# A change to a kernel

A Trainium2 kernel in raw Bass. Each change is traced through the code before it is run; then its result is given, and at the end why.

## The inputs

From the reference program:

~~~python
kernel_name = 'mk_xattn_ffn_d1_seqx_r8_e438d3'
~~~

The reference program's inputs, by name, type and shape:

~~~text
x: float32 [64, 64, 128]
ctx_1024: float32 [64, 64, 128]
mask_BxS2_ff1: float32 [64, 64]
L0_xattn_Wq: float32 [128, 128]
L0_xattn_bq: float32 [128]
L0_xattn_Wk: float32 [128, 128]
L0_xattn_bk: float32 [128]
L0_xattn_Wv: float32 [128, 128]
L0_xattn_bv: float32 [128]
L0_xattn_Wo: float32 [128, 128]
L0_xattn_bo: float32 [128]
L0_ffn_gate_w: float32 [128, 8]
L0_ffn_c_fc: float32 [8, 128, 512]
L0_ffn_fc_bias: float32 [8, 1, 512]
L0_ffn_c_proj: float32 [8, 512, 128]
L0_ffn_proj_bias: float32 [8, 1, 128]
~~~

## The kernel

This version passes the check below. Parts that the changes do not touch are left out, as marked.

~~~python
from contextlib import ExitStack
import concourse.bass as bass
import numpy as np
from concourse import mybir
F32 = mybir.dt.float32
BF16 = mybir.dt.bfloat16
I32 = mybir.dt.int32
U32 = mybir.dt.uint32
ALU = mybir.AluOpType
ACT = mybir.ActivationFunctionType
AX = mybir.AxisListType
P = 128
TG = 4
NOWHERE = 1.0e6
EPS = 1e-5
def wait_before(engine, sem, value, met):
    if not isinstance(value, int):
        value = engine.compute_val(value)
    engine.wait_ge(met, 1)
    engine.wait_ge(sem, value)
def wait_later(engine, sem, value):
    if not isinstance(value, int) or value > 0:
        engine.wait_ge(sem, value)
class Chain:
    def __init__(self, engine, sem, per, turn):
        self.engine, self.sem, self.per, self.base, self.k = engine, sem, per, turn * per, 0
    def step(self, instruction):
        self.k += 1
        instruction.then_inc(self.sem, 1)
        self.engine.wait_ge(self.sem, self.base + self.k)
    def mark(self, instruction):
        self.k += 1
        instruction.then_inc(self.sem, 1)
    def end(self):
        assert self.k == self.per, (self.k, self.per)
def xattn_moe(nc, x, ctx_in, mask, wq, bq, wk, bk, wv, bv, wo, bo, gate_w, c_fc, fc_bias, c_proj, proj_bias, out):
    B, S, D = x.shape
    E, _, HID = c_fc.shape
    N = B * S
    H, DH = 16, D // 16
    PAIRS = H // 2
    GROUPS = N // (TG * P)
    TILES = N // P
    BG = TG * P // S
    TOK = TG * P
    CAP = int(1.25 * N * 2 / E)
    J = CAP // P
    HC = HID // P
    LINE = 2 * N
    ROW = D + 3
    SCALE = float(np.float32(1.0) / np.sqrt(np.float32(DH)))
    LOOPS = (GROUPS - 2) // 2
    assert S == 64 and D == P and CAP == J * P and GROUPS % 2 == 0 and E == 8
    x_v = x.rearrange("b s d -> (b s) d").rearrange("(t p) d -> p t d", p=P)
# ... lines 55 to 63 stand in the diff
        def sem(name):
            return stack.enter_context(nc.semaphore(name))
        bank = [stack.enter_context(nc.psum_tensor(f"bank{i}", [P, 512], F32)) for i in range(8)]
        score_bank, pt_bank, r_bank, o_bank, misc_a, misc_b = bank[0:2], bank[2], bank[3], bank[4:6], bank[6], bank[7]
        ident = sb("ident", [P, P])
        mask_rows = sb("mask_rows", [P, B, S], BF16)
        three_ones = sb("three_ones", [P, P], BF16)
        before = sb("before", [P, P], BF16)
        all_ones = sb("all_ones", [P, P], BF16)
# ... lines 73 to 83 left out
        gate_s = sb("gate_s", [P, E])
        cols = sb("cols", [P, 3])
        q_scale = sb("q_scale", [P, 2])
        q_bias = sb("q_bias", [P, 2])
        bo_b = sb("bo_b", [P, D])
        out_bias = sb("out_bias", [P, D])
        mask_in = sb("mask_in", [B, S])
        mask_f = sb("mask_f", [B, 2, S])
        mask_p = sb("mask_p", [B, 3, S], BF16)
        fc_b = sb("fc_b", [P, E * HC])
        fc_e = [sb(f"fc_e{i}", [P, HC]) for i in range(2)]
        pj_b = sb("pj_b", [P, E, D])
        res = sb("res", [P, TILES, D])
        stats = sb("stats", [P, TILES, 6])
        ln = sb("ln", [P, 4, TILES])
        mean1, rstd1 = ln[:, 0, :], ln[:, 3, :]
        ctx_s = [sb(f"ctx_s{i}", [P, TG, D]) for i in range(2)]
        xn = [sb(f"xn{i}", [P, TG, D]) for i in range(2)]
# ... lines 102 to 105 left out
        k_blk = [sb(f"k_blk{i}", [P, PAIRS, TOK]) for i in range(2)]
        v_blk = [sb(f"v_blk{i}", [P, BG, TG, 2, 2 * DH]) for i in range(2)]
# ... lines 108 to 139 left out
        hT = sb("hT", [P, HC, CAP])
        y_s = [k_blk[0][:, 0:3, :].rearrange("p a b -> p (a b)")[:, 0:CAP].rearrange("p (j d) -> p j d", d=D),
               k_blk[0][:, 4:7, :].rearrange("p a b -> p (a b)")[:, 0:CAP].rearrange("p (j d) -> p j d", d=D)]
# ... lines 143 to 169 stand in the diff
            with engine.Fori(1, GROUPS // 2 - 1) as i:
                body(2 * i, i, 0, False, False)
                body(2 * i + 1, i, 1, False, False)
            body(GROUPS - 2, GROUPS // 2 - 1, 0, False, False)
            body(GROUPS - 1, GROUPS // 2 - 1, 1, False, True)
# ... lines 175 to 179 left out
                body(2 * i + 1, i, 1)
        block = stack.enter_context(nc.Block())
        @block.sync
# ... lines 183 to 188 stand in the diff
                    r = slice(2 * DH * pair, 2 * DH * (pair + 1))
                    sp.dma_start(k_blk[par][r, pair, :], kT[r, :]).then_inc(k_placed[par], 16)
            sp.dma_start(res[:, 0:TG, :], x_v[:, 0:TG, :]).then_inc(x_loaded0, 16)
            load_ctx(0, 0)
            for i, w in enumerate((wq, wk, wv, wo)):
# ... lines 194 to 217 stand in the diff
                sp.dma_start(pj_s[par][:, :, :], c_proj.rearrange("e (c p) d -> p e c d", p=P)[:, bass.ds(e, 1), :, :]
                             .rearrange("p e c d -> p (e c) d")).then_inc(pj_loaded[par], 16)
            def load_window(e, par):
                start = sp.value_load(start_i[0:1, bass.ds(e, 1)], min_val=0, max_val=E * LINE - CAP)
                sp.dma_start(xs[par][:, :, :].rearrange("p j r -> p (j r)"),
                             lines[bass.ds(start, CAP), :].rearrange("(p j) r -> p (j r)", p=P)).then_inc(xs_loaded[par], 16)
# ... lines 224 to 230 left out
            with sp.Fori(0, E // 2 - 1) as i:
                for par in range(2):
                    e = 2 * i + par
                    wait_before(sp, s["down_done"], J * (e + 1), s["consts_made"])
                    load_weights(e + 2, par)
# ... lines 236 to 254 stand in the diff
            pool.memset(ident[:, :], 0.0).then_inc(s["consts_made"], 1)
            pool.memset(before[:, :], 1.0).then_inc(s["consts_made"], 1)
            pool.wait_ge(s["consts_made"], 2)
            pool.affine_select(out=ident[:, :], in_=ident[:, :], compare_op=ALU.not_equal, fill=1.0, base=0,
                               pattern=[[-1, P]], channel_multiplier=1).then_inc(s["consts_made"], 1)
            pool.affine_select(out=before[:, :], in_=before[:, :], compare_op=ALU.is_gt, fill=0.0, base=0,
                               pattern=[[1, P]], channel_multiplier=-1).then_inc(s["consts_made"], 1)
# ... lines 262 to 265 left out
            def rstd(variance, half, out_, n, gate, done):
                pool.tensor_tensor(half, variance, eps_t[:, 0:n], ALU.add).then_inc(s["rstd1_half"], 1)
                pool.wait_ge(s["rstd1_half"], gate)
                pool.tensor_tensor(out_, half, half_t[:, 0:n], ALU.pow).then_inc(done, 1)
            def normalise1(g, par, loop=True):
                wait_later(pool, s["xT_done"], g - 1)
# ... lines 272 to 287 stand in the diff
            pool.iota(number[:, :], pattern=[[P, TILES]], base=0, channel_multiplier=1, allow_small_or_imprecise_dtypes=True)
            pool.iota(slot[:, :], pattern=[[1, J]], base=0, channel_multiplier=J, allow_small_or_imprecise_dtypes=True)
# ... lines 290 to 308 stand in the diff
                            bounds_check=E * LINE - 1, oob_is_err=False).then_inc(scattered[par], 16)
            def power2(g):
                pool.wait_ge(s["ln2_step"], LN2_STEPS * (g + 1))
                wait_later(pool, s["row_done"], g)
                pool.tensor_tensor(rstd2[:, 2, :], aggr2[:, :, 0], minus_t[:, :], ALU.mult)
                rstd(aggr2[:, :, 1], rstd2[:, 0, :], rstd2[:, 1, :], TG, g + 3, s["rstd2_half"])
# ... lines 315 to 354 stand in the diff
                act.wait_ge(s["cT_done"], g + 1)
                wait_later(act, s["v_done"], g)
                copy(cT[:, :], misc_a[:, :], s["cT_copied"])
            def copy_xT(g):
                act.wait_ge(s["xT_done"], g + 1)
                wait_later(act, s["q_done"], g)
# ... lines 361 to 393 left out
            def normalise2(g, half, par):
                act.wait_ge(s["rstd2_done"], g + 1)
                wait_later(act, scattered[par], 16 * 2 * TG * half)
                for t in range(TG):
                    last = act.activation(row[par][:, t, 0:D], res[:, bass.ds(g * TG + t, 1), :].rearrange("p a d -> p (a d)"),
                                          ACT.Identity, bias=rstd2[:, 3, t:t + 1], scale=rstd2[:, 1, t:t + 1])
                last.then_inc(s["row_done"], 1)
            def exp_gap(g):
                act.wait_ge(s["chosen_done"], g + 1)
# ... lines 403 to 427 stand in the diff
                    if b == 3 and not last:
                        copy_q(g + 1, 1 - par)
                    if b == 4 and not last:
# ... lines 431 to 439 stand in the diff
            groups(act, body)
            exp_gap(GROUPS - 2)
            copy_recipT(2 * GROUPS - 1, False)
# ... lines 443 to 454 left out
        def _(dve):
            v = nc.vector
            v.memset(mask_rows[:, :, :], 0.0).then_inc(s["setup"], 1)
            def ln1(t0, t1, turn):
# ... lines 459 to 465 left out
                ch.step(v.tensor_tensor(var, st[:, :, 2], st[:, :, 5], ALU.add))
                ch.step(v.tensor_scalar(var, var, 1.0 / D, None, ALU.mult))
                ch.step(v.tensor_tensor(var, var, tmp, ALU.add))
# ... lines 469 to 478 stand in the diff
            mch.step(v.tensor_copy(mask_p[:, 0, :], mask_f[:, 0, :]))
            mch.step(v.tensor_tensor(mask_f[:, 1, :], mask_f[:, 0, :], mask_p[:, 0, :], ALU.subtract))
# ... lines 481 to 513 stand in the diff
            def top_of(n, k):
                dve.wait_ge(s["scores_done"], n + 1)
                sc = score_bank[k % 2][:, :].rearrange("p (a k) -> p a k", k=S)
                v.reduce_max(top[:, k % 4, :], sc, AX.X).then_inc(s["top_done"], 1)
            def shift(n, k):
# ... lines 519 to 521 left out
                v.tensor_tensor(probs[k % 4][:, :, :], sc,
                                top[:, k % 4, :].rearrange("p (a b) -> p a b", b=1).to_broadcast([P, PAIRS, S]),
                                ALU.subtract).then_inc(s["shifted"], 1)
# ... lines 525 to 535 stand in the diff
                                half_rows[:, :, :].rearrange("p (b h) c -> p b (h c)", b=1).to_broadcast([P, PAIRS, 2 * DH]),
                                ALU.mult).then_inc(s["recip_done"], 1)
            def join_heads(quad, par, q2):
                dve.wait_ge(s["recipT_copied"], quad + 1)
                v.tensor_tensor(o_mul[:, :, :, :].rearrange("p b h q -> p (b h q)"), o_bank[q2][:, :], rT[:, :], ALU.mult).then_inc(s["o_step"], 1)
# ... lines 541 to 547 left out
                v.tensor_tensor(r, misc_b[:, :].rearrange("p (t d) -> p t d", t=TG), r, ALU.add).then_inc(s["res_done"], 1)
# ... lines 549 to 556 left out
            def choose(g):
                dve.wait_ge(s["logits_done"], g + 1)
                ch = Chain(dve, s["route_step"], ROUTE_STEPS, g)
                ch.mark(v.tensor_copy(logits[:, :, :].rearrange("p t e -> p (t e)"), misc_b[:, 0:TG * E]))
                wait_before(dve, s["route_step"], ch.base + 1, s["setup"])
                for t in range(TG):
                    ch.mark(v.max(best[:, t, :], logits[:, t, :]))
                wait_before(dve, s["route_step"], ch.base + 1 + TG, s["setup"])
                for t in range(TG):
                    ch.mark(v.max_index(best_at[:, t, :], best[:, t, :], logits[:, t, :]))
                dve.wait_ge(s["route_step"], ch.base + 1 + 2 * TG)
                wait_later(dve, s["ranks_done"], g)
                ch.step(v.tensor_tensor(chosen[:, :, :, :],
                                        best_at[:, :, 0:2].rearrange("p t (k a) -> p t k a", a=1).to_broadcast([P, TG, 2, E]),
                                        iota8[:, :].rearrange("p (a b e) -> p a b e", a=1, b=1).to_broadcast([P, TG, 2, E]), ALU.is_equal))
                v.tensor_tensor(gap[:, 0, :], best[:, :, 1], best[:, :, 0], ALU.subtract).then_inc(s["chosen_done"], 1)
                ch.mark(v.tensor_tensor(signed[:, :, :, :].rearrange("p t k e -> p t (k e)"), chosen[:, :, :, :].rearrange("p t k e -> p t (k e)"),
                                        sign[:, :, :].rearrange("p k e -> p (k e)").rearrange("p (a c) -> p a c", a=1).to_broadcast([P, TG, 2 * E]), ALU.mult))
                ch.end()
            def place_rows(g, half, par):
                dve.wait_ge(s["ranks_done"], g + 1)
# ... lines 578 to 589 stand in the diff
                v.tensor_copy(row[par][:, :, D + 2], number[:, bass.ds(g * TG, TG)])
                ch.mark(v.tensor_tensor(row[par][:, :, D + 1], row[par][:, :, D], gap[:, 1, :], ALU.mult))
                ch.end()
# ... lines 593 to 595 left out
            def body(g, half, par, first, last):
                for b in range(BG):
                    n = BG * g + b
# ... lines 599 to 619 stand in the diff
            choose(GROUPS - 1)
            place_rows(GROUPS - 1, 0, 1)
            wch = Chain(dve, s["window_step"], WINDOW_STEPS, 1)
# ... lines 623 to 630 left out
            def expert(e, half, par):
# ... lines 632 to 636 left out
                v.tensor_copy(fc_e[par][:, :], fc_b[:, bass.ds(e * HC, HC)]).then_inc(s["bias_done"], 1)
                for i in range(3):
                    copy_xsT(i)
# ... lines 640 to 654 stand in the diff
                    j0, j1 = 4 * i, min(4 * i + 4, J)
                    n = j1 - j0
                    dve.wait_ge(s["down_done"], J * e + j1)
                    v.tensor_tensor(y_s[par][:, j0:j1, :], bank[6 + i % 2][:, 0:n * D].rearrange("p (j d) -> p j d", j=n),
                                    pj_b[:, bass.ds(e, 1), :].to_broadcast([P, n, D]), ALU.add).then_inc(s["y_step"], 1)
# ... lines 660 to 673 stand in the diff
            def transposed(dst, src, done):
                for t in range(TG):
                    last = nc.tensor.transpose(dst[:, t * P:(t + 1) * P], src[:, t, 0:D], ident[:, :])
                last.then_inc(done, 1)
            def task_cT(g, par, ctx_count):
                pe.wait_ge(ctx_loaded[par], 16 * ctx_count)
                transposed(misc_a, ctx_s[par], s["cT_done"])
# ... lines 681 to 689 left out
            def task_v(g):
                pe.wait_ge(s["k_copied"], g + 1)
                w = wv_s.rearrange("p (j a c) -> p j a c", a=2, c=2 * DH)
                for b in range(BG):
                    for pp in range(2):
                        last = mm(misc_a[S * pp:S * (pp + 1), b * S:(b + 1) * S].rearrange("k (j c) -> k j c", j=TG),
                                  cT[:, b * S:(b + 1) * S], w[:, :, pp, :], start=True, stop=True)
                last.then_inc(s["v_done"], 1)
            def task_attn(g, par):
                pe.wait_ge(s["o_step"], 4 * (g + 1))
                for t in range(TG):
                    last = mm(misc_b[:, t * D:(t + 1) * D], oT[par][:, t * P:(t + 1) * P], wo_s, start=True, stop=True)
                last.then_inc(s["attn_done"], 1)
# ... lines 703 to 705 left out
            def task_logits(g):
                pe.wait_ge(s["x2T_copied"], g + 1)
                for t in range(TG):
                    for h in range(2):
                        last = mm(misc_b[S * h:S * (h + 1), t * E:(t + 1) * E], x2T[:, t * P + S * h:t * P + S * (h + 1)], gate_s[:, :],
                                  start=True, stop=True)
                last.then_inc(s["logits_done"], 1)
            def task_ranks(g):
                pe.wait_ge(s["route_step"], ROUTE_STEPS * (g + 1))
                c = 2 * E
                sg = signed[:, :, :, :].rearrange("p t k e -> p (t k e)")
                mm(misc_a[:, 0:TG * c], before[:, :], sg, start=True, stop=False, skip_group_check=True)
                for d in range(1, TG):
                    mm(misc_a[:, d * c:TG * c], all_ones[:, :], sg[:, 0:(TG - d) * c], start=False, stop=False, skip_group_check=True)
                for t in range(TG):
                    last = mm(misc_a[:, TG * c:(TG + 1) * c], all_ones[:, :], sg[:, t * c:(t + 1) * c],
                              start=False, stop=t == TG - 1, skip_group_check=True)
                last.then_inc(s["ranks_done"], 1)
            def scores(n, b, par):
                wait_later(pe, s["shifted"], n - 1)
                m = mask_rows[:, bass.ds(n, 1), :].to_broadcast([P, PAIRS, S])
                bank_ = score_bank[b % 2][:, :].rearrange("p (a k) -> p a k", k=S)
                mm(bank_, three_ones[:, :], m, start=True, stop=False)
                mm(bank_, q_blk[par][:, b, :, :].rearrange("p h q -> p (h q)"), k_blk[par][:, :, b * S:(b + 1) * S],
                   start=False, stop=True).then_inc(s["scores_done"], 1)
# ... lines 731 to 733 left out
            def transpose_probs(n, b, first):
# ... lines 735 to 737 left out
                for j in range(4):
                    last = nc.tensor.transpose(pt_bank[:, j * P:(j + 1) * P],
                                               probs[b % 4][:, 2 * j:2 * j + 2, :].rearrange("p a k -> p (a k)"), ident[:, :])
                last.then_inc(s["probsT_done"], 1)
            def heads(n, b, par, quad):
# ... lines 743 to 751 left out
                nc.tensor.transpose(r_bank[:, q * P:(q + 1) * P], recip_rows[b % 2][:, :, :, :].rearrange("p a h c -> p (a h c)"),
                                    ident[:, :]).then_inc(s["heads_done"], 1)
            pe.wait_ge(s["consts_made"], 5)
            task_xT(0, 0)
            task_cT(0, 0, 1)
            pe.wait_ge(s["w_loaded"], 16 * 4)
# ... lines 758 to 768 stand in the diff
                scores(n, n, 0)
            def body(g, half, par, first, last):
                nh, np_ = (half, 1) if par == 0 else (half + 1, 0)
                for b in range(BG):
# ... lines 773 to 780 left out
                    if b == 0:
                        if not first:
# ... lines 783 to 830 stand in the diff
                    last = nc.tensor.transpose(bank[4 + i % 2][:, (j - 4 * i) * P:(j - 4 * i + 1) * P], xs[par][:, j, 0:D], ident[:, :])
                last.then_inc(s["xsT_done"], 1)
            def expert(e, half, par):
                pe.wait_ge(xs_loaded[par], 16 * (half + 1))
# ... lines 835 to 850 left out
                for j in range(J):
# ... lines 852 to 857 left out
                    for c in range(HC):
                        last = mm(bank[6 + (j // 4) % 2][:, (j % 4) * D:(j % 4 + 1) * D], hT[:, c, j * P:(j + 1) * P], pj_s[par][:, c, :],
# ... lines 860 to 882 left out
~~~

## The check

Each version is built for the chip and then run in the instruction-level simulator with its race detector on. The run must end, and the outputs must be finite and agree with the reference within bounds. A version can fail by a data race, a semaphore race, a deadlock, NaN or inf, wrong values, a read of memory that it has not written, or a refusal by the build. The simulator fills memory that was never written with NaN and refuses most reads of bytes that still belong to an earlier tile.

## Change 1, to the kernel above

~~~diff
--- before.py
+++ after.py
@@ -55,9 +55,8 @@
     ctx_v = ctx_in.rearrange("b s d -> (b s) d").rearrange("(t p) d -> p t d", p=P)
     out_v = out.rearrange("b s d -> (b s) d").rearrange("(t p) d -> p t d", p=P)
     lines = nc.dram_tensor("lines", [E * LINE, ROW], F32, kind="Internal").ap()
-    table = nc.dram_tensor("table", [2 * N, D], F32, kind="Internal").ap()
     lines_fill = lines.rearrange("(e l) r -> e l r", e=E)[:, N:N + CAP, :].rearrange("e (p j) r -> p e (j r)", p=P)
-    table_v = table.rearrange("(k t p) d -> p k t d", k=2, p=P)
+    out_rows = out.rearrange("b s d -> (b s) d")
     with ExitStack() as stack:
         def sb(name, shape, dt=F32):
             return stack.enter_context(nc.sbuf_tensor(name, shape, dt))
@@ -143,27 +142,25 @@
         y_at = [sb(f"y_at{i}", [P, J], I32) for i in range(2)]
         slot_w = [sb(f"slot_w{i}", [P, J]) for i in range(2)]
         slot_t = sb("slot_t", [P, 4, J])
-        y_in = [k_blk[1][:, 2 * i:2 * i + 2, :].rearrange("p k (t d) -> p k t d", d=D) for i in range(4)]
         fill = xs[0]
-        names = """w_loaded small_loaded x_loaded0 x_loaded ctx_loaded0 ctx_loaded1 k_placed0 k_placed1 mask_placed
+        names = """w_loaded small_loaded x_loaded0 x_loaded ctx_loaded0 ctx_loaded1 k_placed0 k_placed1 mask_placed stats_done ones_made
             consts_made fill_made filled setup v_bias_done out_bias_done heads_made inverted ln1_step rstd1_half rstd1_done rstd2_half centred
-            xn_done xT_done cT_done k_done q_done v_done attn_done x2T_done logits_done ranks_done bias_done
+            xn_done xT_done cT_done k_done q_done v_done attn_done x2T_done logits_done ranks_done bias_done ffn_loaded keys_cleared0 keys_cleared1 values_cleared
             xT_copied cT_copied k_copied q_copied v_copied x2T_copied biased
             scores_done top_done shifted exp_done sum_step recip_done probsT_done probsT_copied
             heads_done recipT_copied o_step res_done ln2_step rstd2_done row_done
             route_step chosen_done gap_exp place_step scattered0 scattered1
             window_step start_done xs_loaded0 xs_loaded1 fc_loaded0 fc_loaded1 pj_loaded0 pj_loaded1
             xsT_done xsT_copied up_done gelu_done down_done slot_step y_done y_step y_scattered0 y_scattered1
-            y_loaded sum_done stored""".split()
+            stored""".split()
         s = {n: sem(n) for n in names}
         x_loaded0, ln1_step = s["x_loaded0"], s["ln1_step"]
         ctx_loaded, k_placed = [s["ctx_loaded0"], s["ctx_loaded1"]], [s["k_placed0"], s["k_placed1"]]
         scattered, xs_loaded = [s["scattered0"], s["scattered1"]], [s["xs_loaded0"], s["xs_loaded1"]]
         fc_loaded, pj_loaded = [s["fc_loaded0"], s["fc_loaded1"]], [s["pj_loaded0"], s["pj_loaded1"]]
         y_scattered = [s["y_scattered0"], s["y_scattered1"]]
-        in_loaded = [sem(f"y_loaded{i}") for i in range(4)]
         AHEAD = 2
-        LN1_STEPS, LN2_STEPS, ROUTE_STEPS, PLACE_STEPS, WINDOW_STEPS, SLOT_STEPS = 7, 8, 11, 7, 6, 7
+        LN1_STEPS, LN2_STEPS, ROUTE_STEPS, PLACE_STEPS, WINDOW_STEPS, SLOT_STEPS = 7, 8, 11, 7, 6, 6
         def groups(engine, body):
             body(0, 0, 0, True, False)
             body(1, 0, 1, False, False)
@@ -183,6 +180,9 @@
         def _(sp):
             def load_ctx(g, par):
                 sp.dma_start(ctx_s[par][:, :, :], ctx_v[:, bass.ds(g * TG, TG), :]).then_inc(ctx_loaded[par], 16)
+            def store_residual(g):
+                wait_before(sp, s["res_done"], g + 1, s["consts_made"])
+                sp.dma_start(out_v[:, bass.ds(g * TG, TG), :], res[:, bass.ds(g * TG, TG), :]).then_inc(s["stored"], 16)
             def place_keys(g, par):
                 wait_before(sp, s["k_copied"], g + 1, s["consts_made"])
                 for pair in range(PAIRS):
@@ -194,24 +194,26 @@
                 sp.dma_start(w_in[:, i, :], w).then_inc(s["w_loaded"], 16)
             sp.dma_start(res[:, TG:TILES, :], x_v[:, TG:TILES, :]).then_inc(s["x_loaded"], 16)
             load_ctx(1, 1)
-            sp.wait_ge(s["setup"], 2)
+            sp.dma_start(fc_b[:, :], fc_bias).then_inc(s["ffn_loaded"], 16)
+            sp.dma_start(pj_b[:, :, :], proj_bias.rearrange("e a d -> a e d").to_broadcast([P, E, D])).then_inc(s["ffn_loaded"], 16)
+            sp.wait_ge(s["setup"], 4)
             sp.wait_ge(s["consts_made"], 1)
             for i in range(3):
                 sp.dma_start(mask_rows[i:i + 1, :, :], mask_p[:, i, :]).then_inc(s["mask_placed"], 16)
-            sp.wait_ge(s["fill_made"], 4)
+            sp.wait_ge(s["keys_cleared0"], 1)
             place_keys(0, 0)
             def body(g, half, par, first, last):
-                if last:
-                    return
-                if not first:
-                    wait_before(sp, s["scores_done"], BG * g, s["consts_made"])
-                place_keys(g + 1, 1 - par)
-            def loads(g, half, par, first, last):
                 if not (last or first):
                     wait_before(sp, s["cT_done"], g, s["consts_made"])
                     load_ctx(g + 1, 1 - par)
-                body(g, half, par, first, last)
-            groups(sp, loads)
+                if not last:
+                    if not first:
+                        wait_before(sp, s["scores_done"], BG * g, s["consts_made"])
+                    place_keys(g + 1, 1 - par)
+                if not first:
+                    store_residual(g - 1)
+            groups(sp, body)
+            store_residual(GROUPS - 1)
             def load_weights(e, par):
                 sp.dma_start(fc_s[par][:, :], c_fc.rearrange("e d h -> d e h")[:, bass.ds(e, 1), :].rearrange("d e h -> d (e h)")
                              ).then_inc(fc_loaded[par], 16)
@@ -236,19 +238,6 @@
                     wait_before(sp, s["slot_step"], SLOT_STEPS * (e + 1), s["consts_made"])
                     wait_before(sp, s["xsT_done"], 3 * (e + 1), s["consts_made"])
                     load_window(e + 2, par)
-            for par in range(2):
-                sp.wait_ge(y_scattered[par], 16 * J * E // 2)
-            for g in range(GROUPS):
-                if g >= 4:
-                    sp.wait_ge(s["sum_done"], 2 * (g - 3))
-                for k in range(2):
-                    sp.dma_start(y_in[g % 4][:, k], table_v[:, k, g * TG:(g + 1) * TG, :]).then_inc(in_loaded[g % 4], 16)
-                if g >= 2:
-                    sp.wait_ge(s["sum_done"], 2 * (g - 1))
-                    sp.dma_start(out_v[:, (g - 2) * TG:(g - 1) * TG, :], res[:, (g - 2) * TG:(g - 1) * TG, :]).then_inc(s["stored"], 16)
-            for g in range(GROUPS, GROUPS + 2):
-                sp.wait_ge(s["sum_done"], 2 * (g - 1))
-                sp.dma_start(out_v[:, (g - 2) * TG:(g - 1) * TG, :], res[:, (g - 2) * TG:(g - 1) * TG, :]).then_inc(s["stored"], 16)
             sp.wait_ge(s["stored"], 16 * GROUPS)
         @block.gpsimd
         def _(pool):
@@ -272,16 +261,17 @@
                 x_g = res[:, bass.ds(g * TG, TG), :]
                 m, q = (a[:, bass.ds(g * TG, TG)].rearrange("p (t b) -> p t b", b=1).to_broadcast([P, TG, D]) for a in (mean1, rstd1))
                 pool.tensor_tensor(xn[par][:, :, :], x_g, m, ALU.subtract).then_inc(s["centred"], 1)
-                pool.wait_ge(s["centred"], g + 1)
+                pool.wait_ge(s["centred"], g)
                 pool.tensor_tensor(xn[par][:, :, :], xn[par][:, :, :], q, ALU.mult).then_inc(s["xn_done"], 1)
-            def bias_residual(g):
-                wait_before(pool, s["centred"], g + 1, s["consts_made"])
+            def bias_residual(g, read=False):
+                if not read:
+                    wait_before(pool, s["centred"], g, s["consts_made"])
                 r = res[:, bass.ds(g * TG, TG), :]
                 pool.tensor_tensor(r, r, out_bias[:, :].rearrange("p (a d) -> p a d", a=1).to_broadcast([P, TG, D]), ALU.add).then_inc(s["biased"], 1)
             pool.wait_ge(ln1_step, LN1_STEPS)
             rstd(ln[:, 1, 0:TG], ln[:, 2, 0:TG], ln[:, 3, 0:TG], TG, 1, s["rstd1_done"])
-            pool.wait_ge(s["rstd1_done"], 1)
-            normalise1(0, 0)
+            for i in range(2):
+                pool.memset(v_blk[i][:, :, :, :, :], 0.0).then_inc(s["values_cleared"], 1)
             pool.iota(iota8[:, :], pattern=[[1, E]], base=0, channel_multiplier=0, allow_small_or_imprecise_dtypes=True)
             pool.iota(next_row[:, :, :], pattern=[[1, 2], [LINE, E]], base=N - 1, channel_multiplier=0, allow_small_or_imprecise_dtypes=True)
             pool.iota(middle[:, :], pattern=[[LINE, E]], base=N, channel_multiplier=0, allow_small_or_imprecise_dtypes=True)
@@ -290,19 +280,20 @@
             pool.memset(all_ones[:, :], 1.0)
             pool.memset(sign[:, 0, :], -1.0)
             pool.memset(sign[:, 1, :], 1.0).then_inc(s["consts_made"], 1)
+            pool.memset(k_blk[1][:, :, :], 0.0).then_inc(s["keys_cleared1"], 1)
+            pool.memset(fill[:, :, :], 0.0).then_inc(s["fill_made"], 1)
+            pool.wait_ge(s["fill_made"], 1)
+            pool.memset(fill[:, :, D + 2:D + 3], NOWHERE).then_inc(s["fill_made"], 1)
             pool.wait_ge(ln1_step, 2 * LN1_STEPS)
             rstd(ln[:, 1, TG:TILES], ln[:, 2, TG:TILES], ln[:, 3, TG:TILES], TILES - TG, 2, s["rstd1_done"])
             pool.wait_ge(s["rstd1_done"], 2)
             normalise1(1, 1)
-            pool.wait_ge(s["fill_made"], 6)
+            pool.wait_ge(s["fill_made"], 2)
             for e in range(E):
                 pool.dma_start(lines_fill[:, e, :], fill[:, :, :].rearrange("p j r -> p (j r)")).then_inc(s["filled"], 16)
-            for k in range(2):
-                for t in range(0, TILES, 8):
-                    pool.dma_start(table_v[:, k, t:t + 8, :], fill[:, 0:8, 0:D]).then_inc(s["filled"], 16)
-            def route(g, half, par):
+            def route(g, half, par, tiles=range(TG)):
                 wait_before(pool, s["place_step"], PLACE_STEPS * (g + 1), s["consts_made"])
-                for t in range(TG):
+                for t in tiles:
                     for k in range(2):
                         pool.indirect_dma_start(
                             lines, bass.IndirectOffsetOnAxis(ap=rows_at[par][:, t, k:k + 1], axis=0), row[par][:, t, :], None,
@@ -315,40 +306,46 @@
                 pool.wait_ge(s["rstd2_half"], g + 1)
                 pool.tensor_tensor(rstd2[:, 3, :], rstd2[:, 1, :], rstd2[:, 2, :], ALU.mult).then_inc(s["rstd2_done"], 1)
             pool.wait_ge(s["out_bias_done"], 2)
-            bias_residual(0)
+            pool.wait_ge(s["xn_done"], 1)
+            bias_residual(0, True)
             bias_residual(1)
             def body(g, half, par, first, last):
-                if isinstance(g, int) and g == 1:
-                    pool.wait_ge(s["filled"], 16 * (E + 2 * TILES // 8))
-                if not isinstance(g, int) or g >= 2:
-                    route(g - 2, half - 1, par)
-                if not isinstance(g, int) or g + 2 < GROUPS:
+                if not (isinstance(g, int) and g + 2 >= GROUPS):
                     normalise1(g + 2, par)
                     bias_residual(g + 2)
+                if isinstance(g, int) and g == 1:
+                    pool.wait_ge(s["filled"], 16 * E)
+                if last:
+                    route(g - 2, half - 1, par)
                 if not first:
                     power2(g - 1)
+                if not (last or isinstance(g, int) and g < 2):
+                    route(g - 2, half - 1, par)
             groups(pool, body)
-            route(GROUPS - 2, 0, 0)
+            route(GROUPS - 2, 0, 0, range(0, TG // 2))
             power2(GROUPS - 1)
+            route(GROUPS - 2, 0, 0, range(TG // 2, TG))
             route(GROUPS - 1, 0, 1)
             def scatter(e, half, par):
                 pool.wait_ge(s["slot_step"], SLOT_STEPS * (e + 1))
+                wait_later(pool, y_scattered[1 - par], 16 * J * (half + par))
                 for j in range(J):
                     if j % 4 == 0:
                         wait_before(pool, s["y_done"], 3 * e + j // 4 + 1, s["consts_made"])
                     pool.indirect_dma_start(
-                        table, bass.IndirectOffsetOnAxis(ap=y_at[par][:, j:j + 1], axis=0), y_s[par][:, j, :], None,
-                        bounds_check=2 * N - 1, oob_is_err=False).then_inc(y_scattered[par], 16)
+                        out_rows, bass.IndirectOffsetOnAxis(ap=y_at[par][:, j:j + 1], axis=0), y_s[par][:, j, :], None,
+                        bounds_check=N - 1, oob_is_err=False, compute_op=ALU.add).then_inc(y_scattered[par], 16)
+            pool.wait_ge(s["stored"], 16 * GROUPS)
             experts(pool, scatter)
+            for par in range(2):
+                pool.wait_ge(y_scattered[par], 16 * J * E // 2)
         @block.scalar
         def _(act):
-            act.dma_start(gate_s[:, :], gate_w).then_inc(s["small_loaded"], 16)
-            act.dma_start(mask_in[:, :], mask).then_inc(s["small_loaded"], 16)
             for i, b_ in enumerate((bq, bk, bv)):
                 act.dma_start(cols[:, i:i + 1], b_.rearrange("(p a) -> p a", a=1)).then_inc(s["small_loaded"], 16)
+            act.dma_start(mask_in[:, :], mask).then_inc(s["small_loaded"], 16)
             act.dma_start(bo_b[:, :], bo.rearrange("(a d) -> a d", a=1).to_broadcast([P, D])).then_inc(s["small_loaded"], 16)
-            act.dma_start(fc_b[:, :], fc_bias).then_inc(s["small_loaded"], 16)
-            act.dma_start(pj_b[:, :, :], proj_bias.rearrange("e a d -> a e d").to_broadcast([P, E, D])).then_inc(s["small_loaded"], 16)
+            act.dma_start(gate_s[:, :], gate_w).then_inc(s["small_loaded"], 16)
             def copy(dst, src, done, **bias):
                 act.activation(dst, src, ACT.Identity, **bias).then_inc(done, 1)
             def copy_cT(g):
@@ -403,25 +400,25 @@
                 act.activation(gap[:, 1, :], gap[:, 0, :], ACT.Exp).then_inc(s["gap_exp"], 1)
             copy_xT(0)
             copy_cT(0)
-            act.wait_ge(s["small_loaded"], 16 * 8)
+            act.wait_ge(s["small_loaded"], 16 * 6)
             copy_k(0, 0, 0)
-            act.wait_ge(s["setup"], 4)
+            act.wait_ge(s["setup"], 3)
             copy_q(0, 0)
-            act.wait_ge(s["fill_made"], 6)
+            act.wait_ge(s["values_cleared"], 2)
             copy_v(0, 0)
             for n in range(AHEAD):
                 exp(n, n)
             def body(g, half, par, first, last):
                 for b in range(BG):
                     n = BG * g + b
-                    if b == 0 and (not isinstance(g, int) or g >= 2):
-                        exp_gap(g - 2)
                     copy_probsT(n, b, first)
                     if b == 1:
                         if not last:
                             copy_cT(g + 1)
                         if not first:
                             copy_recipT(2 * g - 1, False)
+                        if not (isinstance(g, int) and g < 2):
+                            exp_gap(g - 2)
                     if b == 2 and not last:
                         copy_xT(g + 1)
                         copy_k(g + 1, half if par == 0 else half + 1, 1 - par)
@@ -431,9 +428,9 @@
                         copy_v(g + 1, 1 - par)
                     if b == 5:
                         copy_recipT(2 * g, first)
-                        if not first:
-                            normalise2(g - 1, half if par == 1 else half - 1, 1 - par)
-                    if b == 6 and not first:
+                    if b == (5 if last else 6) and not first:
+                        normalise2(g - 1, half if par == 1 else half - 1, 1 - par)
+                    if b == (6 if last else 7) and not first:
                         copy_x2T(g - 1)
                     if not (last and b >= BG - AHEAD):
                         exp(n + AHEAD, b + AHEAD)
@@ -469,10 +466,22 @@
                 ch.end()
             dve.wait_ge(x_loaded0, 16)
             for t in range(TG):
-                v.bn_stats(stats[:, t, :], res[:, t, :]).then_inc(s["v_bias_done"], 1)
-            dve.wait_ge(s["v_bias_done"], TG)
+                v.bn_stats(stats[:, t, :], res[:, t, :]).then_inc(s["stats_done"], 1)
+            dve.wait_ge(s["stats_done"], TG)
             ln1(0, TG, 0)
-            dve.wait_ge(s["small_loaded"], 16 * 8)
+            v.memset(k_blk[0][:, 0:2, :], 0.0)
+            dve.wait_ge(s["rstd1_done"], 1)
+            for t in range(TG):
+                last = v.tensor_scalar(xn[0][:, t, :], res[:, t, :], mean1[:, t:t + 1], rstd1[:, t:t + 1], ALU.subtract, ALU.mult)
+            last.then_inc(s["xn_done"], 1)
+            v.memset(k_blk[0][:, 2:PAIRS, :], 0.0).then_inc(s["keys_cleared0"], 1)
+            dve.wait_ge(s["consts_made"], 5)
+            v.reduce_sum(q_scale[:, :], ident[:, :].rearrange("p (a h d) -> p h a d", h=2, d=DH), AX.XY).then_inc(s["out_bias_done"], 1)
+            dve.wait_ge(s["out_bias_done"], 1)
+            v.tensor_scalar(q_scale[:, :], q_scale[:, :], SCALE, None, ALU.mult).then_inc(s["setup"], 1)
+            dve.wait_ge(s["setup"], 2)
+            dve.wait_ge(s["small_loaded"], 16 * 6)
+            v.tensor_scalar(q_bias[:, :], q_scale[:, :], cols[:, 0:1], None, ALU.mult).then_inc(s["setup"], 1)
             mch = Chain(dve, s["window_step"], 6, 0)
             mch.step(v.tensor_scalar(mask_f[:, 0, :], mask_in[:, :], -1.0, 1.0, ALU.mult, ALU.add))
             mch.step(v.tensor_scalar(mask_f[:, 0, :], mask_f[:, 0, :], -1.0e30, None, ALU.mult))
@@ -481,33 +490,18 @@
             mch.step(v.tensor_copy(mask_p[:, 1, :], mask_f[:, 1, :]))
             mch.step(v.tensor_tensor(mask_f[:, 0, :], mask_f[:, 1, :], mask_p[:, 1, :], ALU.subtract))
             v.tensor_copy(mask_p[:, 2, :], mask_f[:, 0, :]).then_inc(s["setup"], 1)
-            dve.wait_ge(s["consts_made"], 5)
-            v.reduce_sum(q_scale[:, :], ident[:, :].rearrange("p (a h d) -> p h a d", h=2, d=DH), AX.XY).then_inc(s["out_bias_done"], 1)
-            dve.wait_ge(s["out_bias_done"], 1)
-            v.tensor_scalar(q_scale[:, :], q_scale[:, :], SCALE, None, ALU.mult).then_inc(s["setup"], 1)
-            dve.wait_ge(s["setup"], 3)
-            v.tensor_scalar(q_bias[:, :], q_scale[:, :], cols[:, 0:1], None, ALU.mult).then_inc(s["setup"], 1)
-            v.memset(three_ones[:, :], 0.0).then_inc(s["fill_made"], 1)
-            dve.wait_ge(s["fill_made"], 1)
-            v.memset(three_ones[0:3, :], 1.0).then_inc(s["fill_made"], 1)
-            v.memset(k_blk[0][:, :, :], 0.0).then_inc(s["fill_made"], 1)
-            v.memset(k_blk[1][:, :, :], 0.0).then_inc(s["fill_made"], 1)
-            for i in range(2):
-                v.memset(v_blk[i][:, :, :, :, :], 0.0)
+            v.memset(three_ones[:, :], 0.0).then_inc(s["ones_made"], 1)
+            dve.wait_ge(s["ones_made"], 1)
+            v.memset(three_ones[0:3, :], 1.0).then_inc(s["ones_made"], 1)
             v.memset(half_rows[:, :, :], 0.0).then_inc(s["heads_made"], 1)
             dve.wait_ge(s["heads_made"], 1)
             for h2 in range(2):
                 v.memset(half_rows[S * h2:S * (h2 + 1), h2, :], 1.0).then_inc(s["heads_made"], 1)
             dve.wait_ge(s["heads_made"], 3)
-            v.memset(fill[:, :, :], 0.0).then_inc(s["fill_made"], 1)
-            dve.wait_ge(s["fill_made"], 5)
-            v.memset(fill[:, :, D + 2:D + 3], NOWHERE).then_inc(s["fill_made"], 1)
             dve.wait_ge(s["x_loaded"], 16)
-            with dve.Fori(1, GROUPS) as g:
-                for t in range(TG):
-                    v.bn_stats(stats[:, bass.ds(g * TG + t, 1), :].rearrange("p a c -> p (a c)"),
-                               res[:, bass.ds(g * TG + t, 1), :].rearrange("p a d -> p (a d)")).then_inc(s["v_bias_done"], 1)
-            dve.wait_ge(s["v_bias_done"], TILES)
+            for t in range(TG, TILES):
+                v.bn_stats(stats[:, t, :], res[:, t, :]).then_inc(s["stats_done"], 1)
+            dve.wait_ge(s["stats_done"], TILES)
             ln1(TG, TILES, 1)
             dve.wait_ge(s["attn_done"], 1)
             v.tensor_tensor(out_bias[:, :], misc_b[:, 0:D], bo_b[:, :], ALU.add).then_inc(s["out_bias_done"], 1)
@@ -525,11 +519,11 @@
             def sums(n, k):
                 dve.wait_ge(s["exp_done"], n + 1)
                 v.reduce_sum(total[:, k % 4, :], probs[k % 4][:, :, :], AX.X).then_inc(s["sum_step"], 1)
-            def invert(n, k, first):
+            def invert(n, k):
                 dve.wait_ge(s["sum_step"], n + 1)
                 v.reciprocal(recip[:, k % 4, :], total[:, k % 4, :]).then_inc(s["inverted"], 1)
-                if not (first and k < 2):
-                    dve.wait_ge(s["heads_done"], n - 1)
+            def spread(n, k):
+                wait_later(dve, s["heads_done"], n - 1)
                 dve.wait_ge(s["inverted"], n + 1)
                 v.tensor_tensor(recip_rows[k % 2][:, :, :, :].rearrange("p a h c -> p a (h c)"),
                                 recip[:, k % 4, :].rearrange("p (a b) -> p a b", b=1).to_broadcast([P, PAIRS, 2 * DH]),
@@ -578,12 +572,12 @@
                 ch = Chain(dve, s["place_step"], PLACE_STEPS, g)
                 nr = next_row[:, :, :].rearrange("p k e -> p (k e)")
                 ch.step(v.tensor_tensor(place[:, :, :, :].rearrange("p t k e -> p t (k e)"),
-                                        misc_a[:, 0:TG * 2 * E].rearrange("p (t c) -> p t c", t=TG),
+                                        misc_b[:, 0:TG * 2 * E].rearrange("p (t c) -> p t c", t=TG),
                                         nr.rearrange("p (a c) -> p a c", a=1).to_broadcast([P, TG, 2 * E]), ALU.add))
                 ch.step(v.tensor_tensor(place[:, :, :, :], place[:, :, :, :], chosen[:, :, :, :], ALU.mult))
                 ch.step(v.reduce_sum(place_f[:, :, :], place[:, :, :, :], AX.X))
                 v.tensor_copy(rows_at[par][:, :, :], place_f[:, :, :])
-                ch.mark(v.tensor_tensor(nr, misc_a[:, TG * 2 * E:(TG + 1) * 2 * E], nr, ALU.add))
+                ch.mark(v.tensor_tensor(nr, misc_b[:, TG * 2 * E:(TG + 1) * 2 * E], nr, ALU.add))
                 dve.wait_ge(s["gap_exp"], g + 1)
                 ch.step(v.tensor_scalar(gap[:, 2, :], gap[:, 1, :], 1.0, None, ALU.add))
                 ch.step(v.reciprocal(row[par][:, :, D], gap[:, 2, :]))
@@ -599,21 +593,27 @@
                     more = not (last and b >= BG - AHEAD)
                     if more:
                         top_of(n + AHEAD, b + AHEAD)
+                    if not (first and b == 0):
+                        spread(n - 1, b + BG - 1)
                     sums(n, b)
                     if more:
                         shift(n + AHEAD, b + AHEAD)
-                    invert(n, b, first)
-                    if b == 0 and (not isinstance(g, int) or g >= 2):
+                    invert(n, b)
+                    late = not (isinstance(g, int) and g < 2)
+                    if b == 0 and late:
+                        choose(g - 2)
+                    if b == (1 if last else 5) and late:
                         place_rows(g - 2, half - 1, par)
-                    if b == 2 and not first:
+                    if b == (1 if last else 2) and not first:
                         join_heads(2 * g - 1, 1 - par, 1)
-                    if b == 4 and not first:
+                    if b == (3 if last else 4) and not first:
                         residual(g - 1)
                     if b == 6:
                         join_heads(2 * g, par, 0)
-                    if b == 7 and not first:
+                    if b == 7 and last:
                         choose(g - 1)
             groups(dve, body)
+            spread(BG * GROUPS - 1, BG - 1)
             place_rows(GROUPS - 2, 0, 0)
             join_heads(2 * GROUPS - 1, 1, 1)
             residual(GROUPS - 1)
@@ -640,15 +640,14 @@
                 wait_later(dve, y_scattered[par], 16 * J * half)
                 dve.wait_ge(xs_loaded[par], 16 * (half + 1))
                 w0, w1, num = (xs[par][:, :, D + i] for i in range(3))
-                sel, diff, num2, none = (slot_t[:, i, :] for i in range(4))
+                sel, diff, none = (slot_t[:, i, :] for i in range(3))
                 ch = Chain(dve, s["slot_step"], SLOT_STEPS, e)
                 ch.mark(v.tensor_scalar(sel, slot[:, :], n_first[:, bass.ds(e, 1)], None, ALU.is_lt))
                 ch.mark(v.tensor_scalar(none, slot[:, :], n_all[:, bass.ds(e, 1)], NOWHERE, ALU.is_ge, ALU.mult))
                 ch.step(v.tensor_tensor(diff, w0, w1, ALU.subtract))
                 ch.step(v.tensor_tensor(diff, diff, sel, ALU.mult))
                 ch.mark(v.tensor_tensor(slot_w[par][:, :], diff, w1, ALU.add))
-                ch.step(v.scalar_tensor_tensor(num2, sel, -float(N), num, ALU.mult, ALU.add))
-                ch.mark(v.scalar_tensor_tensor(y_at[par][:, :], num2, float(N), none, ALU.add, ALU.add))
+                ch.mark(v.tensor_tensor(y_at[par][:, :], num, none, ALU.add))
                 dve.wait_ge(s["slot_step"], ch.base + SLOT_STEPS)
                 ch.end()
                 for i in range(3):
@@ -660,14 +659,8 @@
                     dve.wait_ge(s["y_step"], 3 * e + i + 1)
                     v.tensor_tensor(y_s[par][:, j0:j1, :], y_s[par][:, j0:j1, :],
                                     slot_w[par][:, j0:j1].rearrange("p (j a) -> p j a", a=1).to_broadcast([P, n, D]), ALU.mult).then_inc(s["y_done"], 1)
+            dve.wait_ge(s["ffn_loaded"], 32)
             experts(dve, expert)
-            for g in range(GROUPS):
-                dve.wait_ge(in_loaded[g % 4], 32 * (g // 4 + 1))
-                for k in range(2):
-                    r = res[:, g * TG:(g + 1) * TG, :]
-                    v.tensor_tensor(r, r, y_in[g % 4][:, k], ALU.add).then_inc(s["sum_done"], 1)
-                    if k == 0:
-                        dve.wait_ge(s["sum_done"], 2 * g + 1)
         @block.tensor
         def _(pe):
             mm = nc.tensor.matmul
@@ -758,11 +751,11 @@
             task_k(0)
             task_q(0)
             task_v(0)
-            pe.wait_ge(s["small_loaded"], 16 * 8)
+            pe.wait_ge(s["small_loaded"], 16 * 6)
             pe.wait_ge(s["q_copied"], 2)
             mm(misc_b[:, 0:D], cols[:, 2:3].to_broadcast([P, P]), wo_s, start=True, stop=True).then_inc(s["attn_done"], 1)
             pe.wait_ge(s["v_copied"], 2)
-            pe.wait_ge(s["fill_made"], 4)
+            pe.wait_ge(s["ones_made"], 2)
             pe.wait_ge(s["mask_placed"], 48)
             group_placed(0, 0)
             for n in range(AHEAD + 1):
@@ -783,48 +776,49 @@
                             heads(n - 1, BG - 1, 1 - par, None)
                     else:
                         heads(n - 1, b - 1, par, 2 * g + (b - 1) // 4)
+                    late = not (isinstance(g, int) and g < 2)
                     if b == 0 and not last:
+                        wait_later(pe, s["x2T_copied"], g - 1)
+                        task_cT(g + 1, 1 - par, nh + 1)
+                    if b == 1 and not last:
                         if first:
                             pe.wait_ge(s["out_bias_done"], 2)
-                        else:
-                            wait_later(pe, s["place_step"], PLACE_STEPS * (g - 1))
-                            wait_later(pe, s["route_step"], ROUTE_STEPS * (g - 1))
-                        task_cT(g + 1, 1 - par, nh + 1)
+                        wait_later(pe, s["route_step"], ROUTE_STEPS * (g - 1))
                         task_xT(g + 1, 1 - par)
-                    if b == 1 and not last:
                         task_k(g + 1)
                     if b == 2 and not last:
                         task_q(g + 1)
-                    if b == 3:
-                        if not last:
-                            task_v(g + 1)
-                            pe.wait_ge(s["q_copied"], 2 * (g + 2))
-                        else:
-                            pe.wait_ge(s["route_step"], ROUTE_STEPS * (g - 1))
+                    if b == 3 and not last:
+                        task_v(g + 1)
+                        pe.wait_ge(s["q_copied"], 2 * (g + 2))
                         if not first:
                             task_attn(g - 1, 1 - par)
-                    if b == 5 and not first:
-                        if last:
-                            pe.wait_ge(s["place_step"], PLACE_STEPS * (g - 1))
-                        else:
+                    if b == 4 and not last and late:
+                        pe.wait_ge(s["res_done"], g)
+                        task_ranks(g - 2)
+                    if b == 0 and last:
+                        task_ranks(g - 2)
+                    if b == 1 and last:
+                        pe.wait_ge(s["place_step"], PLACE_STEPS * (g - 1))
+                        task_attn(g - 1, 1 - par)
+                    if b == (5 if last else 6) and not first:
+                        if not last:
                             pe.wait_ge(s["v_copied"], 2 * (g + 2))
                         task_x2T(g - 1, 1 - par)
-                    if b == 6 and not first:
+                    if b == (6 if last else 7) and not first:
                         pe.wait_ge(s["res_done"], g)
+                        wait_later(pe, s["place_step"], PLACE_STEPS * (g - 1))
                         task_logits(g - 1)
-                    if b == 7 and not first:
-                        pe.wait_ge(s["x2T_copied"], g)
+                    if b == 7 and last:
                         task_ranks(g - 1)
             groups(pe, body)
             heads(BG * GROUPS - 1, BG - 1, 1, None)
             g = GROUPS - 1
-            pe.wait_ge(s["route_step"], ROUTE_STEPS * g)
+            pe.wait_ge(s["place_step"], PLACE_STEPS * g)
             task_attn(g, 1)
-            pe.wait_ge(s["place_step"], PLACE_STEPS * g)
             task_x2T(g, 1)
             pe.wait_ge(s["res_done"], g + 1)
             task_logits(g)
-            pe.wait_ge(s["x2T_copied"], g + 1)
             task_ranks(g)
             def slots_T(e, par, half, i):
                 for j in range(4 * i, min(4 * i + 4, J)):
~~~

### Trace

Step 1. Hunks in order.
- DRAM: `table` and `table_v` go; `out_rows` is a row view of `out`.
- Names: `y_in`, `in_loaded`, `y_loaded` and `sum_done` go. `stats_done`, `ones_made`, `ffn_loaded`, `keys_cleared0/1` and `values_cleared` come. SLOT_STEPS goes 7 to 6.
- sync: `store_residual(g)` stores `res` into `out` during the loop; `fc_b` and `pj_b` load here; waits become `setup` 4 and `keys_cleared0` 1; the tail loop goes.
- gpsimd: group 0 of normalise1 goes and `centred` waits drop by one; memsets of `v_blk`, `k_blk[1]` and `fill` move here; route is reordered; scatter adds into `out_rows`.
- scalar: 6 small loads; `exp_gap` at b 1; normalise2 and copy_x2T shift by one b.
- vector: group 0 normalised here; setup reordered; invert split into invert and spread; place_rows reads `misc_b`; choose moves to b 0; the slot arithmetic is shorter.
- tensor: cT at b 0, xT at b 1, attn at b 3, `task_ranks(g - 2)` at b 4, x2T at b 6, logits at b 7, with new waits.

Step 2. Setup counts. Small loads: 3 + 1 + 1 + 1 = 6, and all waits say 16 * 6. `setup`: mask_rows 1, q_scale 2, q_bias 3, mask_p[2] 4. Scalar waits 3 for q_bias and sync waits 4 for the mask pieces. `consts_made` 5 on gpsimd needs nothing from vector, and `rstd1_done` 1 needs ln1_step 7, which vector issues before it waits for 1. No cycle appears.

Step 3. Group 0 on vector. `tensor_scalar(xn[0]..., mean1, rstd1, subtract, mult)` follows `rstd1_done` 1, which gpsimd gives after ln1_step 7. Both pointer scalars are fp32 and complete. `centred` then counts from group 1: normalise1(1) makes it 1, and `wait_ge(centred, g)` waits for 1. For g = 2 it is 2. The counts agree.

Step 4. Is mixing vector and gpsimd on `xn_done` a semaphore race? Gpsimd's first increment follows `wait_ge(ln1_step, 14)`, and vector issues those steps after its own `xn_done` increment in a strict FIFO queue. Value 1 can only be vector's, so the wait before `bias_residual(0, True)` means what it says.

Step 5. No printed line waits for `keys_cleared1`. Could `place_keys(1, 1)` write `k_blk[1]` before the memset? It waits for `k_copied` 2, so for task_k(1), which the tensor queue issues after task_xT(1). That transposes xn[1], whose gpsimd writes come after the memset of `k_blk[1]`. A core takes the next gpsimd instruction only after its share of the previous one, so the later completion covers the memset. The wait inside task_xT is left out, but the path is sound if it names `xn_done` g + 1.

Step 6. Output accumulation. All residual stores must land first: gpsimd waits `stored` 16 * GROUPS. Expert e waits on the other parity: e = 1 has half 0, par 1, and waits 16 * J; e = 2 has half 1, par 0, and waits 16 * J * 1; e = 3 waits 16 * J * 2. These are full counts of expert e - 1, and e - 2 follows through the chain. The Trainium skill's DMA page says an accumulate must wait for earlier ones on the same bytes and that indices within one DMA must be unique. A token's two experts differ, so each token occurs once per expert. Unused slots get at least 1e6, above N - 1. The y path holds.

Step 7. sync order. Body g loads ctx g + 1 after cT_done g, places keys g + 1, then waits res_done g for store g - 1. Vector gives that at b 4 of body g, while the next ctx load is needed only in body g + 1. No deadlock.

Step 8. slot_step: marks sel and none, steps diff and diff, marks slot_w and y_at, 6 in all. `ch.step` on diff waits base + 3, covering none before y_at reads it.

Step 9. PSUM banks after the move of ranks. place_rows now has `misc_b[:, 0:TG * 2 * E]` and `misc_b[:, TG * 2 * E:(TG + 1) * 2 * E]`. What does task_ranks write? Its printed lines lie in no hunk: `mm(misc_a[:, 0:TG * c], before[:, :], sg, start=True, ...)` and `last = mm(misc_a[:, TG * c:(TG + 1) * c], ...)`. The writer stays on bank 6 and the reader is on bank 7. The producer and consumer no longer share a bank.

Step 10. What else holds misc_a when ranks is issued? Body g = 2, par 0, tensor queue:
- b 3: task_v(3) writes `misc_a[S * pp:..., b * S:...]`, all 512 columns, and increments `v_done`; then `pe.wait_ge(s["q_copied"], 8)` and task_attn(1) into misc_b.
- b 4: `pe.wait_ge(s["res_done"], 2)`, then task_ranks(0), whose waits are only `route_step` 11. It writes misc_a columns 0 to 79 with start=True.
Scalar runs `copy_v(g + 1, 1 - par)` at b 4, the evacuation of what task_v left; its body is left out, but task_v's output exists only in misc_a.

Step 11. Does anything order copy_v(3) before task_ranks(0)? `res_done` 2 comes from vector's residual(1), which follows attn_done and so o_step; the recipT copy behind o_step is scalar work at b 1. `q_copied` 8 is scalar work at b 3. `route_step` 11 is choose(0), vector work at b 0. None follows copy_v at b 4. The `v_copied` wait stands later, before task_x2T at b 6. The tensor write and the scalar read of bank 6 are unordered. The Trainium skill's PSUM page calls two engines on one bank and quadrant at once a collision, so this is a conflict as well as an overwrite. The same happens in every body from 2 to GROUPS - 2.

Step 12. Consequence on values. place_rows(0) at b 5 of body 2 waits `ranks_done` 1 and then reads misc_b, which holds group 1's attention product. The places and the running `next_row` become meaningless, and colliding rows in `lines` may follow. Wrong values would result even where timing hides the race.

Step 13. Remaining moves. spread(n - 1) waits heads_done n - 2 for its recip_rows slot, and vector's spread precedes the next one. logits at b 7 waits place_step, which suits ranks in misc_b and confirms which bank the new order assumes. Nothing earlier than body 2 fails.

Step 14. Weighing. The bank mismatch is certain. Its first effect is the unordered write of misc_a in body 2, b 4, against the scalar copy of v, before any output can be compared. The forecast is a data race, with wrong values behind it as the second possibility.

Verdict before the run: it fails with a data race (chance of passing: 3 in 100).

### Result

The version failed with a data race.

~~~text
PsumBankConflict: PSUM bank conflict (core 0): Activation READ(bank6) and the earlier PE WRITE(bank6) both use PSUM bank 6, partitions 0-31, and nothing orders them: the earlier instruction is PE instruction #365 and engine Activation is only synchronized with PE instructions through #352.
Prior Instruction I-3734 :  PE Matmult out=[dt.float32@bank6_set+64:[[512, 128], [1, 16]]] in=[dt.bfloat16@signed_set+48:[[64, 128], [1, 16]], dt.bfloat16@all_ones_set:[[128, 128], [1, 128]]] start_tensor_calc=False stop_tensor_calc=True tile_size=(128, 128) tile_position=(0, 0)  update:S[ranks_done]++1
Current Instruction I-1120 : ACT Activation wait:S[v_done]>=R[Activation_tmp_1063] out=[dt.float32@v_blk1_set:[[1024, 64], [32, 32], [1, 16]]] in=[dt.float32@bank6_set:[[512, 64], [1, 512]], 0, 1, 0] func=ActivationFunctionType.Identity  update:S[v_copied]++1
~~~

## Trying a fix

Steps 9 to 11 found this: PE #365, the `ranks_done` Matmult at `bank6`+64, is `task_ranks` in `misc_a`; the Activation read of `bank6` is `copy_v`, synchronized only through #352. The three matmul calls must write `misc_b`, where `place_rows` reads and the new waits assume them.

~~~diff
--- before.py
+++ after.py
@@ -708,9 +708,9 @@
                 c = 2 * E
                 sg = signed[:, :, :, :].rearrange("p t k e -> p (t k e)")
-                mm(misc_a[:, 0:TG * c], before[:, :], sg, start=True, stop=False, skip_group_check=True)
+                mm(misc_b[:, 0:TG * c], before[:, :], sg, start=True, stop=False, skip_group_check=True)
                 for d in range(1, TG):
-                    mm(misc_a[:, d * c:TG * c], all_ones[:, :], sg[:, 0:(TG - d) * c], start=False, stop=False, skip_group_check=True)
+                    mm(misc_b[:, d * c:TG * c], all_ones[:, :], sg[:, 0:(TG - d) * c], start=False, stop=False, skip_group_check=True)
                 for t in range(TG):
-                    last = mm(misc_a[:, TG * c:(TG + 1) * c], all_ones[:, :], sg[:, t * c:(t + 1) * c],
+                    last = mm(misc_b[:, TG * c:(TG + 1) * c], all_ones[:, :], sg[:, t * c:(t + 1) * c],
                               start=False, stop=t == TG - 1, skip_group_check=True)
                 last.then_inc(s["ranks_done"], 1)
~~~

Ranks leave bank 6, so `copy_v` has no rival there. In bank 7 the `res_done` wait puts ranks after the residual read, and `place_step` holds the logits back until `place_rows` has read. In the last body `route_step` covers the read by `choose`, and `place_step` guards the next attention product. No count changes. The remaining risk is a second fault in the large reordering, likely in a left-out wait. Chance of passing: 87 in 100.

The patched version passed the check.

The run confirms that, with the three outputs in `misc_b`, the bank 6 conflict is gone and the check ends without another fault; the patched version was not run on a chip. The patch cures the fault: writer and reader share a bank again, with no wait added and no part of the change given up. The doubt about left-out waits came to nothing here, though no run tested the other hunks alone.

## Why change 1 failed

The PSUM page supplies the rule: two engines on one bank and quadrant must be ordered. Before the change, `task_ranks(g - 1)` stood at b 7, behind the b 5 wait for `v_copied`, and `place_rows` read the bank that ranks wrote. A chip would be harmed: where the two accesses overlap, the page reports colliding reads returning wrong data with error 1004, and the wrong-bank read spoils the routing on any timing.

The trace in hindsight. Steps 9 to 11 decided it. Step 5 rested on the left-out wait in `task_xT`, and step 10 on the left-out body of `copy_v`; the message settles step 10 by showing the bank 6 read. Step 12's consequence, `place_rows` reading the attention product, was not run to its result; the patched version does not have it. The pass also shows that the check accepts the key clearing and the accumulation into `out` of steps 5 and 6.

To carry over. When a change moves a PSUM task to another place in the loop or redirects its reader to another bank, check that writer and reader still use one bank, and that some chain of waits still orders the task after the evacuation of whatever last filled the bank it writes.
